# A change to a kernel

A Trainium2 kernel in Tile for eight cores. Each change is traced through the code before it is run; then its result is given, and at the end why.

## The inputs

From the reference program:

~~~python
kernel_name = 'mk_adj_resnorm_d4_adj_r2_c570d3'
~~~

The reference program's inputs, by name, type and shape, before any split over the cores:

~~~text
x: bfloat16 [128, 128, 256]
adj: bfloat16 [128, 128, 128]
L0_gnn_W1: bfloat16 [256, 256]
L0_gnn_b1: bfloat16 [256]
L0_gnn_W2: bfloat16 [256, 256]
L0_gnn_b2: bfloat16 [256]
L0_gnn_W3: bfloat16 [256, 256]
L0_gnn_b3: bfloat16 [256]
L1_gnn_W1: bfloat16 [512, 256]
L1_gnn_b1: bfloat16 [512]
L1_gnn_gamma: bfloat16 [512]
L1_gnn_beta: bfloat16 [512]
L1_gnn_W2: bfloat16 [256, 512]
L1_gnn_b2: bfloat16 [256]
L2_gnn_W_qk: bfloat16 [128, 256]
L2_gnn_W_v: bfloat16 [256, 256]
L3_gnn_Wv: bfloat16 [256, 256]
L3_gnn_bv: bfloat16 [256]
L3_gnn_aw: bfloat16 [512, 1]
L3_gnn_ab: bfloat16 [1]
L3_gnn_Wk: bfloat16 [3, 256, 256]
L3_gnn_bk: bfloat16 [3, 256]
~~~

## The kernel

This version passes the check below.

~~~python
import concourse.bass as bass
from concourse import mybir
from concourse.libnrt import ArmIdentity, PhysicalAddress, get_dma_mask_from_physical
from concourse.masks import make_identity
NCORES = 8
N = 128
F = 256
G = 4
EPS = 1e-5
def input_shard_spec():
    ax = ("core_a", "core_b", "hbm")
    return {"x": (ax, None, None), "adj": (ax, None, None)}
def kernel(tc, ins, outs):
    nc = tc.nc
    bf = mybir.dt.bfloat16
    f32 = mybir.dt.float32
    A = mybir.AluOpType
    AF = mybir.ActivationFunctionType
    AX = mybir.AxisListType
    PSUM = bass.MemoryType.PSUM
    x, adj, out = ins["x"], ins["adj"], outs[0]
    NG = x.shape[0]
    NGRP = NG // G
    node = {}
    for n4 in range(2):
        for k in range(128):
            arm = ArmIdentity(n4 * 128 + k, n=256)
            node[(n4, arm.logical)] = k
    with (
        tc.tile_pool(name="const", bufs=1) as cp,
        tc.tile_pool(name="work", bufs=2) as wp,
        tc.tile_pool(name="dram", bufs=1, space=bass.MemoryType.DRAM) as dp,
        tc.tile_pool(name="psum", bufs=6, space=PSUM) as pp,
        tc.tile_pool(name="psm", bufs=2, space=PSUM) as sp,
    ):
        land = dp.tile([NCORES, NG, N, F], bf, name="land")
        xa = cp.tile([128, NG, F], bf, name="xa")
        an = cp.tile([128, NG, N], bf, name="an")
        w1 = cp.tile([128, 2, F], bf, name="w1")
        w2 = cp.tile([128, 2, F], bf, name="w2")
        w3 = cp.tile([128, 2, F], bf, name="w3")
        lw1 = cp.tile([128, 4, F], bf, name="lw1")
        lw2 = cp.tile([128, 2, 512], bf, name="lw2")
        wqk = cp.tile([128, F], bf, name="wqk")
        wvv = cp.tile([128, 2, F], bf, name="wvv")
        wv3 = cp.tile([128, 2, F], bf, name="wv3")
        wk = cp.tile([128, 3, 2, F], bf, name="wk")
        bk3 = cp.tile([3, F], bf, name="bk3")
        NROW = 256 * 3 + 512 * 3 + 256 + 256 + 512 + 32
        rows = cp.tile([1, NROW], bf, name="rows")
        def ld(dst, src):
            nc.sync.dma_start(out=dst, in_=src)
        def wview(w):
            return w.rearrange("(k p) h -> p k h", p=128)
        for i in range(0, NG, 4):
            ld(an[:, i:i + 4, :], adj[i:i + 4].rearrange("g n m -> n g m"))
            ld(xa[:, i:i + 4, :], x[i:i + 4].rearrange("g n f -> n g f"))
            if i == 0:
                ld(w1[:], wview(ins["L0_gnn_W1"]))
                off = {}
                pos = 0
                for nm, sz in (("L0_gnn_b1", 256), ("L0_gnn_b2", 256), ("L1_gnn_b1", 512), ("L1_gnn_gamma", 512),
                               ("L1_gnn_beta", 512), ("L0_gnn_b3", 256), ("L1_gnn_b2", 256), ("L3_gnn_bv", 256),
                               ("L3_gnn_aw", 512), ("L3_gnn_ab", 1)):
                    src = ins[nm]
                    src = src.rearrange("a b -> (b a)") if len(src.shape) == 2 else src
                    nc.scalar.dma_start(out=rows[0:1, pos:pos + sz], in_=src.rearrange("(o a) -> o a", o=1))
                    off[nm] = pos
                    pos += sz
                ld(w2[:], wview(ins["L0_gnn_W2"]))
                ld(w3[:], wview(ins["L0_gnn_W3"]))
                ld(lw1[:], wview(ins["L1_gnn_W1"]))
                ld(lw2[:], wview(ins["L1_gnn_W2"]))
                ld(wqk[:], ins["L2_gnn_W_qk"][:, :])
                ld(wvv[:], wview(ins["L2_gnn_W_v"]))
                ld(wv3[:], wview(ins["L3_gnn_Wv"]))
                for kk in range(3):
                    ld(wk[:, kk], wview(ins["L3_gnn_Wk"][kk]))
                ld(bk3[:], ins["L3_gnn_bk"][:, :])
        ident = cp.tile([128, 128], bf, name="ident")
        make_identity(nc, ident[:])
        identf = cp.tile([128, 128], f32, name="identf")
        nc.vector.tensor_copy(identf[:], ident[:])
        ones = cp.tile([128, 128], bf, name="ones")
        nc.gpsimd.memset(ones[:], 1.0)
        onesf = cp.tile([128, 1], bf, name="onesf")
        nc.gpsimd.memset(onesf[:], 1.0)
        neghalf = cp.tile([128, G], f32, name="neghalf")
        nc.gpsimd.memset(neghalf[:], -0.5)
        def mm(o, l, r, s, e):
            nc.tensor.matmul(o, l, r, start=s, stop=e)
        def pt(dt=f32, w=512):
            return pp.tile([128, w], dt, name="mm", tag="mm")
        def ptb():
            return pp.tile([128, 1024], bf, name="mmb", tag="mm")
        def ps(w=64):
            return sp.tile([128, 512], f32, name="sm", tag="sm")
        PG = 4
        AT = cp.tile([128, NG, N], bf, name="AT")
        HT = cp.tile([128, NG, N], bf, name="HT")
        PT = cp.tile([128, NG, N], bf, name="PT")
        def prep(i):
            s = slice(i, i + PG)
            p = ptb()
            for g in range(PG):
                nc.tensor.transpose(p[:, g * N:(g + 1) * N], an[:, i + g, :], ident[:])
            nc.vector.tensor_copy(AT[:, s, :].rearrange("p g n -> p (g n)"), p[:, 0:PG * N])
            nc.vector.tensor_scalar(HT[:, s, :].rearrange("p g n -> p (g n)"),
                                    AT[:, s, :].rearrange("p g n -> p (g n)"), 0.0, None, A.not_equal)
            be = wp.tile([128, PG], f32, name="be")
            nc.vector.tensor_reduce(be[:], HT[:, s, :], AX.X, A.add)
            nc.vector.tensor_scalar(be[:], be[:], 1.0, None, A.max)
            nc.vector.reciprocal(be[:], be[:])
            bh = wp.tile([128, PG, N], bf, name="bh")
            nc.gpsimd.tensor_tensor(bh[:], HT[:, s, :], be[:].unsqueeze(2).to_broadcast([128, PG, N]), A.mult)
            sm = ps()
            for g in range(PG):
                mm(sm[:, g:g + 1], HT[:, i + g, :], AT[:, i + g, 0:1], True, True)
            d0 = wp.tile([128, PG], f32, name="d0")
            d1 = wp.tile([128, PG], f32, name="d1")
            dn = wp.tile([128, PG], f32, name="dn")
            nc.vector.tensor_copy(d0[:], sm[:, 0:PG])
            nc.vector.tensor_scalar(d1[:], d0[:], 1e-37, None, A.max)
            nc.vector.reciprocal(d1[:], d1[:])
            nc.vector.scalar_tensor_tensor(dn[:], d0[:], 0.0, d1[:], A.is_gt, A.mult)
            p0 = pt()
            for g in range(PG):
                mm(p0[:, g * N:(g + 1) * N], HT[:, i + g, :], bh[:, g, :], True, True)
            pn = wp.tile([128, PG, N], bf, name="pn")
            nc.vector.tensor_tensor(pn[:], p0[:].rearrange("p (g n) -> p g n", g=PG),
                                    dn[:].unsqueeze(2).to_broadcast([128, PG, N]), A.mult)
            p2 = ptb()
            for g in range(PG):
                nc.tensor.transpose(p2[:, g * N:(g + 1) * N], pn[:, g, :], ident[:])
            nc.scalar.copy(PT[:, s, :].rearrange("p g n -> p (g n)"), p2[:, 0:PG * N])
        def col_prep():
            sm = ps()
            for j in range(18):
                mm(sm[:, j:j + 1], rows[0:1, j * 128:(j + 1) * 128], ones[0:1, 0:1], True, True)
            cols = cp.tile([128, 20], f32, name="cols")
            nc.vector.tensor_copy(cols[:, 0:18], sm[:, 0:18])
            return cols
        def bcast_prep():
            p = pt()
            o = off["L0_gnn_b3"]
            mm(p[:], ones[0:1, :], rows[0:1, o:o + 512], True, True)
            b3 = cp.tile([128, F], bf, name="b3B")
            b2h = cp.tile([128, F], bf, name="b2h")
            nc.scalar.copy(b3[:], p[:, 0:256])
            nc.scalar.mul(b2h[:], p[:, 256:512], 0.5)
            return b3, b2h
        lw1T = cp.tile([128, 2, 512], bf, name="lw1T")
        w2T = cp.tile([128, 4, F], bf, name="w2T")
        gc = cp.tile([128, 4, F], bf, name="gc")
        bw2 = cp.tile([128, F], f32, name="bw2")
        wqkT = cp.tile([128, 2, 128], bf, name="wqkT")
        wvT = cp.tile([128, 2, F], bf, name="wvT")
        a1c = cp.tile([128, 2], bf, name="a1c")
        a2b = cp.tile([128, 2, 128], bf, name="a2b")
        cab = cp.tile([128, 1], f32, name="cab")
        def l1_prep(cols):
            p = ptb()
            for kc in range(2):
                for hc in range(4):
                    nc.tensor.transpose(p[:, kc * 512 + hc * 128: kc * 512 + hc * 128 + 128],
                                        lw1[:, hc, kc * 128:(kc + 1) * 128], ident[:])
            nc.scalar.copy(lw1T[:].rearrange("p k h -> p (k h)"), p[:])
            p = ptb()
            for hc in range(4):
                for jc in range(2):
                    nc.tensor.transpose(p[:, hc * 256 + jc * 128: hc * 256 + jc * 128 + 128],
                                        lw2[:, jc, hc * 128:(hc + 1) * 128], ident[:])
            nc.vector.tensor_copy(w2T[:].rearrange("p k h -> p (k h)"), p[:])
            gt = cp.tile([128, 4, F], bf, name="gt")
            be = cp.tile([128, 4, 128], bf, name="betaB")
            for hc in range(4):
                nc.vector.tensor_scalar(gt[:, hc], w2T[:, hc], cols[:, 8 + hc:9 + hc], None, A.mult)
                nc.vector.tensor_scalar(be[:, hc], ones[:], cols[:, 12 + hc:13 + hc], None, A.mult)
            onem = cp.tile([128, 128], bf, name="onem")
            nc.gpsimd.memset(onem[:], 1.0 / 512)
            p = pt()
            for hc in range(4):
                mm(p[:, 0:256], onem[:], gt[:, hc], hc == 0, hc == 3)
            for hc in range(4):
                mm(p[:, 256:512], be[:, hc], w2T[:, hc], hc == 0, hc == 3)
            for hc in range(4):
                nc.vector.tensor_tensor(gc[:, hc], gt[:, hc], p[:, 0:256], A.subtract)
            nc.vector.tensor_copy(bw2[:], p[:, 256:512])
        def l2_prep():
            p = ptb()
            for kc in range(2):
                nc.tensor.transpose(p[:, kc * 128:(kc + 1) * 128], wqk[:, kc * 128:(kc + 1) * 128], ident[:])
            for kc in range(2):
                for jc in range(2):
                    nc.tensor.transpose(p[:, 256 + kc * 256 + jc * 128: 256 + kc * 256 + jc * 128 + 128],
                                        wvv[:, jc, kc * 128:(kc + 1) * 128], ident[:])
            nc.scalar.copy(wqkT[:].rearrange("p k h -> p (k h)"), p[:, 0:256])
            nc.scalar.copy(wvT[:].rearrange("p k h -> p (k h)"), p[:, 256:768])
        def l3_prep():
            o = off["L3_gnn_aw"]
            p = pt()
            mm(p[:], ones[0:1, :], rows[0:1, o:o + 512], True, True)
            awb = cp.tile([128, 512], f32, name="awb")
            nc.vector.tensor_copy(awb[:], p[:])
            scr = cp.tile([128, 256], f32, name="scr")
            af = cp.tile([128, 4], f32, name="af")
            for kc in range(2):
                for h in range(2):
                    nc.vector.scalar_tensor_tensor(scr[:], wv3[:, kc], 1.0, awb[:, h * 256:(h + 1) * 256],
                                                   A.mult, A.mult, accum_out=af[:, kc * 2 + h:kc * 2 + h + 1])
            for kc in range(2):
                nc.vector.tensor_copy(a1c[:, kc:kc + 1], af[:, kc * 2:kc * 2 + 1])
                nc.vector.tensor_scalar(a2b[:, kc], ones[:], af[:, kc * 2 + 1:kc * 2 + 2], None, A.mult)
            sm = ps()
            ob = off["L3_gnn_bv"]
            oa = off["L3_gnn_ab"]
            mm(sm[:, 0:256], ones[0:1, :], rows[0:1, ob:ob + 256], True, True)
            mm(sm[:, 256:257], ones[0:1, :], rows[0:1, oa:oa + 1], True, True)
            nc.vector.tensor_tensor(scr[:], awb[:, 0:256], awb[:, 256:512], A.add)
            c0 = cp.tile([128, 1], f32, name="c0")
            scr2 = cp.tile([128, 256], f32, name="scr2")
            nc.vector.scalar_tensor_tensor(scr2[:], scr[:], 1.0, sm[:, 0:256], A.mult, A.mult, accum_out=c0[:])
            nc.vector.tensor_tensor(cab[:], c0[:], sm[:, 256:257], A.add)
        def flat(t):
            return t.rearrange("p g f -> p (g f)")
        def cpA(o, i):
            nc.scalar.copy(o, i)
        def cpD(o, i):
            nc.vector.tensor_copy(o, i)
        def reluA(o, i, b):
            nc.scalar.activation(o, i, AF.Relu, bias=b)
        def reluD(o, i, b):
            nc.vector.tensor_scalar(o, i, b, 0.0, A.add, A.max)
        def t2k(name):
            return wp.tile([128, 2, 512], bf, name=name, tag="t2k", bufs=8)
        def gview(t):
            return t.rearrange("p a (b f) -> p (a b) f", b=2)
        def ax(src, rhs, g0, o, eng):
            for kc in range(2):
                p = pt()
                for g in range(G):
                    mm(p[:, g * 128:(g + 1) * 128], src[:, g, kc * 128:(kc + 1) * 128], rhs[:, g0 + g, :], True, True)
                eng[kc](o[:, kc], p[:])
        def xw(xT, wgt, o, eng):
            for h in range(2):
                p = pt()
                for g2 in range(2):
                    g = h * 2 + g2
                    for kc in range(2):
                        mm(p[:, g2 * 256:(g2 + 1) * 256], xT[:, kc, g * N:(g + 1) * N], wgt[:, kc, :], kc == 0, kc == 1)
                eng(h, p)
        def stats(y):
            st = wp.tile([128, G, 6], f32, name="st", bufs=3)
            mv = wp.tile([128, G, 2], f32, name="mv", bufs=3)
            for g in range(G):
                nc.vector.bn_stats(st[:, g], y[:, g])
            for g in range(G):
                nc.vector.bn_aggr(mv[:, g], st[:, g])
            ve = wp.tile([128, G], f32, name="ve", bufs=3)
            rs = wp.tile([128, G], f32, name="rs", bufs=3)
            nm = wp.tile([128, G], f32, name="nm", bufs=3)
            nc.vector.tensor_scalar(ve[:], mv[:, :, 1], EPS, None, A.add)
            nc.gpsimd.tensor_tensor(rs[:], ve[:], neghalf[:], A.pow)
            nc.vector.scalar_tensor_tensor(nm[:], mv[:, :, 0], -1.0, rs[:], A.mult, A.mult)
            return rs, nm
        def norm(y, o, rs, nm):
            for g in range(G):
                nc.gpsimd.tensor_scalar(o[:, g], y[:, g], rs[:, g:g + 1], nm[:, g:g + 1], A.mult, A.add)
        def transpose_x(xt):
            p = ptb()
            for kc in range(2):
                for g in range(G):
                    nc.tensor.transpose(p[:, kc * 512 + g * 128: kc * 512 + g * 128 + 128],
                                        xt[:, g, kc * 128:(kc + 1) * 128], ident[:])
            o = wp.tile([128, 2, 512], bf, name="xT", bufs=3)
            nc.vector.tensor_copy(flat(o[:]), p[:])
            return o
        def newy():
            return wp.tile([128, G, F], f32, name="y", bufs=3)
        def newxo():
            return wp.tile([128, G, F], bf, name="xo", bufs=5)
        def newxb():
            return wp.tile([128, G, F], f32, name="xb", bufs=3)
        def group(qi, cst):
            g0 = qi * G
            cols, b3, b2h = cst["cols"], cst["b3"], cst["b2h"]
            xb = newxb()
            nc.gpsimd.tensor_tensor(xb[:], xa[:, g0:g0 + G, :], b3[:].unsqueeze(1).to_broadcast([128, G, F]), A.add)
            u = t2k("u")
            ax(xa[:, g0:g0 + G, :], AT, g0, u, (cpA, cpD))
            yield
            x1T = t2k("x1T")
            for hc in range(2):
                p = pt()
                for kc in range(2):
                    mm(p[:], w1[:, kc, hc * 128:(hc + 1) * 128], u[:, kc, :], kc == 0, kc == 1)
                (reluA, reluD)[hc](x1T[:, hc], p[:], cols[:, hc:hc + 1])
            yield
            s2 = t2k("s2")
            xw(x1T, w2, s2, lambda h, p: cpA(s2[:, h], p[:]))
            yield
            x2T = t2k("x2T")
            s2g = gview(s2[:])
            for hc in range(2):
                p = pt()
                for g in range(G):
                    mm(p[:, g * 128:(g + 1) * 128], s2g[:, g, hc * 128:(hc + 1) * 128], AT[:, g0 + g, :], True, True)
                (reluA, reluD)[hc](x2T[:, hc], p[:], cols[:, 2 + hc:3 + hc])
            yield
            s3 = t2k("s3")
            xw(x2T, w3, s3, lambda h, p: cpA(s3[:, h], p[:]))
            yield
            y = newy()
            s3g = gview(s3[:])
            for h in range(2):
                p = pt()
                for g2 in range(2):
                    g = h * 2 + g2
                    mm(p[:, g2 * 256:(g2 + 1) * 256], AT[:, g0 + g, :], s3g[:, g], True, True)
                nc.vector.tensor_tensor(flat(y[:, 2 * h:2 * h + 2]), p[:], flat(xb[:, 2 * h:2 * h + 2]), A.add)
            yield
            rs, nm = stats(y)
            yield
            xo = newxo()
            norm(y, xo, rs, nm)
            if qi == 0:
                l1_prep(cols)
            yield
            xb = newxb()
            nc.gpsimd.tensor_tensor(xb[:], xo[:], b2h[:].unsqueeze(1).to_broadcast([128, G, F]), A.add)
            u = t2k("uu")
            ax(xo, PT, g0, u, (cpA, cpD))
            yield
            r = wp.tile([128, 4, 512], bf, name="r")
            r2 = wp.tile([128, 4, 512], bf, name="r2")
            for hc in range(4):
                p = pt()
                for kc in range(2):
                    mm(p[:], lw1T[:, kc, hc * 128:(hc + 1) * 128], u[:, kc, :], kc == 0, kc == 1)
                reluA(r[:, hc], p[:], cols[:, 4 + hc:5 + hc])
                nc.vector.tensor_tensor(r2[:, hc], r[:, hc], r[:, hc], A.mult)
            yield
            z = wp.tile([128, G, F], bf, name="z")
            sm = ps()
            pz = []
            for h in range(2):
                p = pt()
                pz.append(p)
                for g2 in range(2):
                    g = h * 2 + g2
                    for hc in range(4):
                        mm(p[:, g2 * 256:(g2 + 1) * 256], r[:, hc, g * N:(g + 1) * N], gc[:, hc, :], hc == 0, hc == 3)
                    for k, src in ((0, r), (1, r2)):
                        for hc in range(4):
                            mm(sm[:, k * G + g:k * G + g + 1], src[:, hc, g * N:(g + 1) * N], onesf[:], hc == 0, hc == 3)
            t = wp.tile([128, 2, G], f32, name="t")
            nc.vector.tensor_scalar(flat(t[:]), sm[:, 0:2 * G], 1.0 / 512, None, A.mult)
            m2 = wp.tile([128, G], f32, name="m2")
            nc.vector.tensor_tensor(m2[:], t[:, 0], t[:, 0], A.mult)
            nc.vector.scalar_tensor_tensor(m2[:], t[:, 1], EPS, m2[:], A.add, A.subtract)
            nc.vector.tensor_scalar(m2[:], m2[:], EPS, None, A.max)
            rs = wp.tile([128, G], f32, name="rsi")
            nc.gpsimd.tensor_tensor(rs[:], m2[:], neghalf[:], A.pow)
            for g in range(G):
                nc.vector.scalar_tensor_tensor(z[:, g], pz[g // 2][:, (g % 2) * 256:(g % 2) * 256 + 256],
                                               rs[:, g:g + 1], bw2[:], A.mult, A.add)
            yield
            y = newy()
            for h in range(2):
                p = pt()
                for g2 in range(2):
                    g = h * 2 + g2
                    mm(p[:, g2 * 256:(g2 + 1) * 256], PT[:, g0 + g, :], z[:, g], True, True)
                nc.vector.scalar_tensor_tensor(flat(y[:, 2 * h:2 * h + 2]), flat(xb[:, 2 * h:2 * h + 2]), 2.0, p[:],
                                               A.mult, A.add)
            if qi == 0:
                l2_prep()
            yield
            rs, nm = stats(y)
            yield
            xo = newxo()
            norm(y, xo, rs, nm)
            yield
            xT = transpose_x(xo)
            yield
            qk = wp.tile([128, G, 128], bf, name="qk")
            p = pt()
            for g in range(G):
                for kc in range(2):
                    mm(p[:, g * 128:(g + 1) * 128], xT[:, kc, g * N:(g + 1) * N], wqkT[:, kc, :], kc == 0, kc == 1)
            cpA(flat(qk[:]), p[:])
            yield
            sm = ps()
            for g in range(G):
                mm(sm[:, g * 64:(g + 1) * 64], AT[:, g0 + g, :], qk[:, g, 64:128], True, True)
            wv = wp.tile([128, G], f32, name="wv")
            wscr = wp.tile([128, 64], f32, name="wscr")
            for g in range(G):
                nc.vector.scalar_tensor_tensor(wscr[:], sm[:, g * 64:(g + 1) * 64], 0.125, qk[:, g, 0:64],
                                               A.mult, A.mult, accum_out=wv[:, g:g + 1])
            if qi == 0:
                l3_prep()
            yield
            sm = ps()
            nc.tensor.transpose(sm[0:G, 0:128], wv[:], identf[:])
            mx = wp.tile([G, 4], f32, name="mx")
            nc.vector.tensor_reduce(mx[:, 0:1], sm[0:G, 0:128], AX.X, A.max, negate=True)
            e = wp.tile([G, 128], f32, name="e")
            nc.scalar.activation(e[:], sm[0:G, 0:128], AF.Exp, bias=mx[:, 0:1], accum_out=mx[:, 1:2])
            nc.vector.reciprocal(mx[:, 2:3], mx[:, 1:2])
            nc.vector.tensor_scalar(e[:], e[:], mx[:, 2:3], None, A.mult)
            yield
            sm = ps()
            mm(sm[:, 0:G], e[:], identf[0:G, 0:G], True, True)
            at = wp.tile([128, G], f32, name="at")
            nc.vector.tensor_copy(at[:], sm[:, 0:G])
            y = newy()
            def evy2(h, p):
                for g2 in range(2):
                    g = h * 2 + g2
                    nc.vector.scalar_tensor_tensor(y[:, g], p[:, g2 * 256:(g2 + 1) * 256], at[:, g:g + 1], xo[:, g],
                                                   A.mult, A.add)
            xw(xT, wvT, y, evy2)
            yield
            rs, nm = stats(y)
            yield
            xo = newxo()
            norm(y, xo, rs, nm)
            yield
            xT = transpose_x(xo)
            yield
            p = pt()
            for kc in range(2):
                mm(p[:], a2b[:, kc, :], xT[:, kc, :], kc == 0, kc == 1)
            sm = ps()
            for g in range(G):
                for kc in range(2):
                    mm(sm[:, g:g + 1], xT[:, kc, g * N:(g + 1) * N], a1c[:, kc:kc + 1], kc == 0, kc == 1)
            sj = wp.tile([128, G], f32, name="sj")
            nc.vector.tensor_scalar(sj[:], sm[:, 0:G], cab[:, 0:1], None, A.add)
            sj2 = wp.tile([128, G], f32, name="sj2")
            nc.vector.tensor_scalar(sj2[:], sj[:], 0.2, None, A.mult)
            ea = wp.tile([128, G, N], bf, name="ea")
            eb = wp.tile([128, G, N], bf, name="eb")
            for g in range(G):
                nc.scalar.activation(ea[:, g], p[:, g * N:(g + 1) * N], AF.Exp, bias=sj[:, g:g + 1])
                nc.scalar.activation(eb[:, g], p[:, g * N:(g + 1) * N], AF.Exp, bias=sj2[:, g:g + 1], scale=0.2)
            al = wp.tile([128, G, N], bf, name="al")
            nc.vector.tensor_tensor(flat(al[:]), flat(ea[:]), flat(eb[:]), A.max)
            nc.vector.tensor_tensor(al[:], al[:], AT[:, g0:g0 + G, :], A.mult)
            y2 = t2k("y2")
            xw(xT, wk[:, 2], y2, lambda h, p: cpA(y2[:, h], p[:]))
            yield
            sm = ps()
            for g in range(G):
                mm(sm[:, g:g + 1], al[:, g], onesf[:], True, True)
            rr = wp.tile([128, G], f32, name="rr")
            nc.vector.tensor_scalar(rr[:], sm[:, 0:G], 1e-12, None, A.add)
            nc.vector.reciprocal(rr[:], rr[:])
            rb = wp.tile([128, G], bf, name="rb")
            nc.vector.tensor_copy(rb[:], rr[:])
            yield
            p = pt()
            for g in range(G):
                mm(p[:, g * N:(g + 1) * N], rb[:, g:g + 1].to_broadcast([128, 128]), ident[:], True, True)
            tt = wp.tile([128, G, N], bf, name="tt")
            nc.vector.tensor_tensor(flat(tt[:]), flat(al[:]), p[:], A.mult)
            yield
            y1 = t2k("y1")
            y2g = gview(y2[:])
            for h in range(2):
                p = pt()
                for g2 in range(2):
                    g = h * 2 + g2
                    po = p[:, g2 * 256:(g2 + 1) * 256]
                    for kc in range(2):
                        mm(po, xT[:, kc, g * N:(g + 1) * N], wk[:, 1, kc, :], kc == 0, False)
                    mm(po, tt[:, g], y2g[:, g], False, True)
                cpA(y1[:, h], p[:])
            yield
            y = newy()
            y1g = gview(y1[:])
            for h in range(2):
                p = pt()
                for g2 in range(2):
                    g = h * 2 + g2
                    po = p[:, g2 * 256:(g2 + 1) * 256]
                    mm(po, ones[0:3, :], bk3[:], True, False)
                    for kc in range(2):
                        mm(po, xT[:, kc, g * N:(g + 1) * N], wk[:, 0, kc, :], False, False)
                    mm(po, tt[:, g], y1g[:, g], False, True)
                nc.vector.scalar_tensor_tensor(flat(y[:, 2 * h:2 * h + 2]), p[:], 0.0, flat(xo[:, 2 * h:2 * h + 2]),
                                               A.max, A.add)
            yield
            rs, nm = stats(y)
            yield
            of = wp.tile([128, G, F], bf, name="of")
            norm(y, of, rs, nm)
            send(qi, of)
        def send(qi, of):
            g0 = qi * G
            for arm in tc.SwitchCoreId([mybir.EngineType.Pool, mybir.EngineType.SP], n=256):
                me = arm.logical % 8
                base = arm.logical - me
                n4 = int(arm) // 128
                if me == 0:
                    cc.wait_entry_barrier(synchronizes=[])
                    nc.sync.dma_start(out=out[g0:g0 + G].rearrange("g n f -> n g f"), in_=of[:])
                    tot = 0
                    for r in range(1, 8):
                        src = node[(n4, base + r)]
                        tot += bin(get_dma_mask_from_physical(src, int(arm) % 128)).count("1")
                    cc.wait_inc(cc.sems[qi], tot, acquire=[land[:]])
                    nc.sync.dma_start(
                        out=out.rearrange("(r q) n f -> r q (n f)", r=8)[1:8, g0:g0 + G],
                        in_=land[1:8, g0:g0 + G].rearrange("r q n f -> r q (n f)"))
                else:
                    dst = node[(n4, base)]
                    pa = PhysicalAddress.from_phys(dst, node_id=n4)
                    cc.remote_dma(land[me, g0:g0 + G].rearrange("g n f -> n g f"), of[:], remote_sem=cc.sems[qi],
                                  pid=pa.pnc, routing_id=pa.rid,
                                  dma_engine_mask=get_dma_mask_from_physical(int(arm) % 128, dst))
        with tc.collective(replica_groups=[list(range(8))], shared_outs=[land[:]], sems=NGRP) as cc:
            cst = {}
            prep(0)
            cst["cols"] = col_prep()
            cst["b3"], cst["b2h"] = bcast_prep()
            SKEW = 2
            gens = []
            step = 0
            while True:
                if step % SKEW == 0 and step // SKEW < NGRP:
                    qi = step // SKEW
                    if qi:
                        prep(qi * G)
                    gens.append(group(qi, cst))
                live = []
                for gnr in gens:
                    try:
                        next(gnr)
                        live.append(gnr)
                    except StopIteration:
                        pass
                gens = live
                step += 1
                if not gens:
                    break
~~~

## The check

Each version is built for the chip and then run in the instruction-level simulator with its race detector on. The run must end, and the outputs must be finite and agree with the reference within bounds. A version can fail by a data race, a semaphore race, a deadlock, NaN or inf, wrong values, a read of memory that it has not written, or a refusal by the build. The simulator fills memory that was never written with NaN and refuses most reads of bytes that still belong to an earlier tile. Tile gives a tile its slot at its first write; tiles of one tag take their slots in the order in which the code first writes them, while other ready work may be reordered; a deadlock over slots is found when the kernel is built.

## Change 1, to the kernel above

~~~diff
--- before.py
+++ after.py
@@ -33,7 +33,8 @@
         tc.tile_pool(name="psum", bufs=6, space=PSUM) as pp,
         tc.tile_pool(name="psm", bufs=2, space=PSUM) as sp,
     ):
-        land = dp.tile([NCORES, NG, N, F], bf, name="land")
+        land = dp.tile([NCORES, NG // 2, N, F], bf, name="land")
+        lands = cp.tile([128, NCORES - 1, NG // 2, F], bf, name="lands")
         xa = cp.tile([128, NG, F], bf, name="xa")
         an = cp.tile([128, NG, N], bf, name="an")
         w1 = cp.tile([128, 2, F], bf, name="w1")
@@ -52,31 +53,34 @@
             nc.sync.dma_start(out=dst, in_=src)
         def wview(w):
             return w.rearrange("(k p) h -> p k h", p=128)
-        for i in range(0, NG, 4):
+        off = {}
+        pos = 0
+        for nm, sz in (("L0_gnn_b1", 256), ("L0_gnn_b2", 256), ("L1_gnn_b1", 512), ("L1_gnn_gamma", 512),
+                       ("L1_gnn_beta", 512), ("L0_gnn_b3", 256), ("L1_gnn_b2", 256), ("L3_gnn_bv", 256),
+                       ("L3_gnn_aw", 512), ("L3_gnn_ab", 1)):
+            src = ins[nm]
+            src = src.rearrange("a b -> (b a)") if len(src.shape) == 2 else src
+            nc.scalar.dma_start(out=rows[0:1, pos:pos + sz], in_=src.rearrange("(o a) -> o a", o=1))
+            off[nm] = pos
+            pos += sz
+        def ldq(i):
             ld(an[:, i:i + 4, :], adj[i:i + 4].rearrange("g n m -> n g m"))
             ld(xa[:, i:i + 4, :], x[i:i + 4].rearrange("g n f -> n g f"))
-            if i == 0:
-                ld(w1[:], wview(ins["L0_gnn_W1"]))
-                off = {}
-                pos = 0
-                for nm, sz in (("L0_gnn_b1", 256), ("L0_gnn_b2", 256), ("L1_gnn_b1", 512), ("L1_gnn_gamma", 512),
-                               ("L1_gnn_beta", 512), ("L0_gnn_b3", 256), ("L1_gnn_b2", 256), ("L3_gnn_bv", 256),
-                               ("L3_gnn_aw", 512), ("L3_gnn_ab", 1)):
-                    src = ins[nm]
-                    src = src.rearrange("a b -> (b a)") if len(src.shape) == 2 else src
-                    nc.scalar.dma_start(out=rows[0:1, pos:pos + sz], in_=src.rearrange("(o a) -> o a", o=1))
-                    off[nm] = pos
-                    pos += sz
-                ld(w2[:], wview(ins["L0_gnn_W2"]))
-                ld(w3[:], wview(ins["L0_gnn_W3"]))
-                ld(lw1[:], wview(ins["L1_gnn_W1"]))
-                ld(lw2[:], wview(ins["L1_gnn_W2"]))
-                ld(wqk[:], ins["L2_gnn_W_qk"][:, :])
-                ld(wvv[:], wview(ins["L2_gnn_W_v"]))
-                ld(wv3[:], wview(ins["L3_gnn_Wv"]))
-                for kk in range(3):
-                    ld(wk[:, kk], wview(ins["L3_gnn_Wk"][kk]))
-                ld(bk3[:], ins["L3_gnn_bk"][:, :])
+        ldq(0)
+        ld(w1[:], wview(ins["L0_gnn_W1"]))
+        ldq(4)
+        ld(w2[:], wview(ins["L0_gnn_W2"]))
+        ldq(8)
+        ld(w3[:], wview(ins["L0_gnn_W3"]))
+        ldq(12)
+        ld(lw1[:], wview(ins["L1_gnn_W1"]))
+        ld(lw2[:], wview(ins["L1_gnn_W2"]))
+        ld(wqk[:], ins["L2_gnn_W_qk"][:, :])
+        ld(wvv[:], wview(ins["L2_gnn_W_v"]))
+        ld(wv3[:], wview(ins["L3_gnn_Wv"]))
+        for kk in range(3):
+            ld(wk[:, kk], wview(ins["L3_gnn_Wk"][kk]))
+        ld(bk3[:], ins["L3_gnn_bk"][:, :])
         ident = cp.tile([128, 128], bf, name="ident")
         make_identity(nc, ident[:])
         identf = cp.tile([128, 128], f32, name="identf")
@@ -85,8 +89,20 @@
         nc.gpsimd.memset(ones[:], 1.0)
         onesf = cp.tile([128, 1], bf, name="onesf")
         nc.gpsimd.memset(onesf[:], 1.0)
-        neghalf = cp.tile([128, G], f32, name="neghalf")
-        nc.gpsimd.memset(neghalf[:], -0.5)
+        epst = cp.tile([128, 1], f32, name="epst")
+        nc.gpsimd.memset(epst[:], EPS)
+        nhalf = cp.tile([128, G], f32, name="nhalf")
+        nc.gpsimd.memset(nhalf[:], -0.5)
+        omean = cp.tile([128, 128], bf, name="omean")
+        nc.gpsimd.memset(omean[:], 1.0 / 256)
+        def rstd(rs, var, eps, act):
+            lv = wp.tile([128, G], f32, name="lv")
+            if act:
+                nc.scalar.activation(lv[:], var, AF.Sqrt, bias=eps)
+                nc.vector.reciprocal(rs, lv[:])
+            else:
+                nc.vector.tensor_scalar(lv[:], var, EPS, None, A.add)
+                nc.gpsimd.tensor_tensor(rs, lv[:], nhalf[:], A.pow)
         def mm(o, l, r, s, e):
             nc.tensor.matmul(o, l, r, start=s, stop=e)
         def pt(dt=f32, w=512):
@@ -104,22 +120,25 @@
             p = ptb()
             for g in range(PG):
                 nc.tensor.transpose(p[:, g * N:(g + 1) * N], an[:, i + g, :], ident[:])
-            nc.vector.tensor_copy(AT[:, s, :].rearrange("p g n -> p (g n)"), p[:, 0:PG * N])
+            nc.scalar.copy(AT[:, s, :].rearrange("p g n -> p (g n)"), p[:, 0:PG * N])
+            hn = wp.tile([128, PG, N], bf, name="hn")
+            nc.vector.tensor_scalar(hn[:].rearrange("p g n -> p (g n)"),
+                                    an[:, s, :].rearrange("p g n -> p (g n)"), 0.0, None, A.not_equal)
             nc.vector.tensor_scalar(HT[:, s, :].rearrange("p g n -> p (g n)"),
                                     AT[:, s, :].rearrange("p g n -> p (g n)"), 0.0, None, A.not_equal)
             be = wp.tile([128, PG], f32, name="be")
-            nc.vector.tensor_reduce(be[:], HT[:, s, :], AX.X, A.add)
-            nc.vector.tensor_scalar(be[:], be[:], 1.0, None, A.max)
+            sm = ps()
+            for g in range(PG):
+                mm(sm[:, g:g + 1], hn[:, g], onesf[:], True, True)
+                mm(sm[:, PG + g:PG + g + 1], HT[:, i + g, :], AT[:, i + g, 0:1], True, True)
+            nc.vector.tensor_scalar(be[:], sm[:, 0:PG], 1.0, None, A.max)
             nc.vector.reciprocal(be[:], be[:])
             bh = wp.tile([128, PG, N], bf, name="bh")
             nc.gpsimd.tensor_tensor(bh[:], HT[:, s, :], be[:].unsqueeze(2).to_broadcast([128, PG, N]), A.mult)
-            sm = ps()
-            for g in range(PG):
-                mm(sm[:, g:g + 1], HT[:, i + g, :], AT[:, i + g, 0:1], True, True)
             d0 = wp.tile([128, PG], f32, name="d0")
             d1 = wp.tile([128, PG], f32, name="d1")
             dn = wp.tile([128, PG], f32, name="dn")
-            nc.vector.tensor_copy(d0[:], sm[:, 0:PG])
+            nc.vector.tensor_copy(d0[:], sm[:, PG:2 * PG])
             nc.vector.tensor_scalar(d1[:], d0[:], 1e-37, None, A.max)
             nc.vector.reciprocal(d1[:], d1[:])
             nc.vector.scalar_tensor_tensor(dn[:], d0[:], 0.0, d1[:], A.is_gt, A.mult)
@@ -147,7 +166,10 @@
             b3 = cp.tile([128, F], bf, name="b3B")
             b2h = cp.tile([128, F], bf, name="b2h")
             nc.scalar.copy(b3[:], p[:, 0:256])
-            nc.scalar.mul(b2h[:], p[:, 256:512], 0.5)
+            bm = cp.tile([128, 1], f32, name="bm")
+            nc.vector.tensor_reduce(bm[:], p[:, 256:512], AX.X, A.add)
+            nc.vector.tensor_scalar(bm[:], bm[:], 1.0 / 256, None, A.mult)
+            nc.vector.tensor_scalar(b2h[:], p[:, 256:512], bm[:, 0:1], 0.5, A.subtract, A.mult)
             return b3, b2h
         lw1T = cp.tile([128, 2, 512], bf, name="lw1T")
         w2T = cp.tile([128, 4, F], bf, name="w2T")
@@ -158,7 +180,16 @@
         a1c = cp.tile([128, 2], bf, name="a1c")
         a2b = cp.tile([128, 2, 128], bf, name="a2b")
         cab = cp.tile([128, 1], f32, name="cab")
+        def centre(w, c, n):
+            p = pt()
+            for jc in range(2):
+                mm(p[:, 0:n], omean[:], w[:, jc, :], jc == 0, jc == 1)
+            for jc in range(2):
+                nc.vector.tensor_tensor(c[:, jc, :], w[:, jc, :], p[:, 0:n], A.subtract)
+        lw2c = cp.tile([128, 2, 512], bf, name="lw2c")
+        wvc = cp.tile([128, 2, F], bf, name="wvc")
         def l1_prep(cols):
+            centre(lw2, lw2c, 512)
             p = ptb()
             for kc in range(2):
                 for hc in range(4):
@@ -169,7 +200,7 @@
             for hc in range(4):
                 for jc in range(2):
                     nc.tensor.transpose(p[:, hc * 256 + jc * 128: hc * 256 + jc * 128 + 128],
-                                        lw2[:, jc, hc * 128:(hc + 1) * 128], ident[:])
+                                        lw2c[:, jc, hc * 128:(hc + 1) * 128], ident[:])
             nc.vector.tensor_copy(w2T[:].rearrange("p k h -> p (k h)"), p[:])
             gt = cp.tile([128, 4, F], bf, name="gt")
             be = cp.tile([128, 4, 128], bf, name="betaB")
@@ -187,13 +218,14 @@
                 nc.vector.tensor_tensor(gc[:, hc], gt[:, hc], p[:, 0:256], A.subtract)
             nc.vector.tensor_copy(bw2[:], p[:, 256:512])
         def l2_prep():
+            centre(wvv, wvc, 256)
             p = ptb()
             for kc in range(2):
                 nc.tensor.transpose(p[:, kc * 128:(kc + 1) * 128], wqk[:, kc * 128:(kc + 1) * 128], ident[:])
             for kc in range(2):
                 for jc in range(2):
                     nc.tensor.transpose(p[:, 256 + kc * 256 + jc * 128: 256 + kc * 256 + jc * 128 + 128],
-                                        wvv[:, jc, kc * 128:(kc + 1) * 128], ident[:])
+                                        wvc[:, jc, kc * 128:(kc + 1) * 128], ident[:])
             nc.scalar.copy(wqkT[:].rearrange("p k h -> p (k h)"), p[:, 0:256])
             nc.scalar.copy(wvT[:].rearrange("p k h -> p (k h)"), p[:, 256:768])
         def l3_prep():
@@ -249,45 +281,56 @@
                     for kc in range(2):
                         mm(p[:, g2 * 256:(g2 + 1) * 256], xT[:, kc, g * N:(g + 1) * N], wgt[:, kc, :], kc == 0, kc == 1)
                 eng(h, p)
-        def stats(y):
+        def stats(y, act):
             st = wp.tile([128, G, 6], f32, name="st", bufs=3)
             mv = wp.tile([128, G, 2], f32, name="mv", bufs=3)
             for g in range(G):
                 nc.vector.bn_stats(st[:, g], y[:, g])
             for g in range(G):
                 nc.vector.bn_aggr(mv[:, g], st[:, g])
-            ve = wp.tile([128, G], f32, name="ve", bufs=3)
-            rs = wp.tile([128, G], f32, name="rs", bufs=3)
-            nm = wp.tile([128, G], f32, name="nm", bufs=3)
-            nc.vector.tensor_scalar(ve[:], mv[:, :, 1], EPS, None, A.add)
-            nc.gpsimd.tensor_tensor(rs[:], ve[:], neghalf[:], A.pow)
+            rs = wp.tile([128, G], f32, name="rs", bufs=4)
+            nm = wp.tile([128, G], f32, name="nm", bufs=4)
+            rstd(rs[:], mv[:, :, 1], epst[:, 0:1], act)
             nc.vector.scalar_tensor_tensor(nm[:], mv[:, :, 0], -1.0, rs[:], A.mult, A.mult)
             return rs, nm
+        def stats0(y, act):
+            ss = wp.tile([128, G], f32, name="ss", bufs=3)
+            junk = wp.tile([128, F], bf, name="junk")
+            for g in range(G):
+                nc.scalar.activation(junk[:], y[:, g], AF.Square, scale=1.0 / 16, accum_out=ss[:, g:g + 1])
+            rs = wp.tile([128, G], f32, name="rs", bufs=4)
+            rstd(rs[:], ss[:], epst[:, 0:1], act)
+            return rs, None
         def norm(y, o, rs, nm):
             for g in range(G):
-                nc.gpsimd.tensor_scalar(o[:, g], y[:, g], rs[:, g:g + 1], nm[:, g:g + 1], A.mult, A.add)
+                if nm is None:
+                    nc.gpsimd.tensor_scalar(o[:, g], y[:, g], rs[:, g:g + 1], 1.0, A.mult, A.mult)
+                else:
+                    nc.gpsimd.tensor_scalar(o[:, g], y[:, g], rs[:, g:g + 1], nm[:, g:g + 1], A.mult, A.add)
         def transpose_x(xt):
             p = ptb()
             for kc in range(2):
                 for g in range(G):
                     nc.tensor.transpose(p[:, kc * 512 + g * 128: kc * 512 + g * 128 + 128],
                                         xt[:, g, kc * 128:(kc + 1) * 128], ident[:])
-            o = wp.tile([128, 2, 512], bf, name="xT", bufs=3)
+            o = wp.tile([128, 2, 512], bf, name="xT", bufs=4)
             nc.vector.tensor_copy(flat(o[:]), p[:])
             return o
         def newy():
-            return wp.tile([128, G, F], f32, name="y", bufs=3)
+            return wp.tile([128, G, F], bf, name="y", bufs=4)
         def newxo():
-            return wp.tile([128, G, F], bf, name="xo", bufs=5)
+            return wp.tile([128, G, F], bf, name="xo", bufs=8)
         def newxb():
-            return wp.tile([128, G, F], f32, name="xb", bufs=3)
+            return wp.tile([128, G, F], bf, name="xb", bufs=3)
         def group(qi, cst):
             g0 = qi * G
             cols, b3, b2h = cst["cols"], cst["b3"], cst["b2h"]
-            xb = newxb()
-            nc.gpsimd.tensor_tensor(xb[:], xa[:, g0:g0 + G, :], b3[:].unsqueeze(1).to_broadcast([128, G, F]), A.add)
+            def mkxb():
+                t = newxb()
+                nc.gpsimd.tensor_tensor(t[:], xa[:, g0:g0 + G, :], b3[:].unsqueeze(1).to_broadcast([128, G, F]), A.add)
+                return t
             u = t2k("u")
-            ax(xa[:, g0:g0 + G, :], AT, g0, u, (cpA, cpD))
+            ax(xa[:, g0:g0 + G, :], AT, g0, u, (cpA, cpA))
             yield
             x1T = t2k("x1T")
             for hc in range(2):
@@ -307,6 +350,7 @@
                     mm(p[:, g * 128:(g + 1) * 128], s2g[:, g, hc * 128:(hc + 1) * 128], AT[:, g0 + g, :], True, True)
                 (reluA, reluD)[hc](x2T[:, hc], p[:], cols[:, 2 + hc:3 + hc])
             yield
+            xb = mkxb()
             s3 = t2k("s3")
             xw(x2T, w3, s3, lambda h, p: cpA(s3[:, h], p[:]))
             yield
@@ -319,19 +363,19 @@
                     mm(p[:, g2 * 256:(g2 + 1) * 256], AT[:, g0 + g, :], s3g[:, g], True, True)
                 nc.vector.tensor_tensor(flat(y[:, 2 * h:2 * h + 2]), p[:], flat(xb[:, 2 * h:2 * h + 2]), A.add)
             yield
-            rs, nm = stats(y)
+            rs, nm = stats(y, True)
             yield
             xo = newxo()
             norm(y, xo, rs, nm)
             if qi == 0:
                 l1_prep(cols)
             yield
+            u = t2k("uu")
+            ax(xo, PT, g0, u, (cpA, cpA))
+            yield
             xb = newxb()
             nc.gpsimd.tensor_tensor(xb[:], xo[:], b2h[:].unsqueeze(1).to_broadcast([128, G, F]), A.add)
-            u = t2k("uu")
-            ax(xo, PT, g0, u, (cpA, cpD))
-            yield
-            r = wp.tile([128, 4, 512], bf, name="r")
+            r = wp.tile([128, 4, 512], bf, name="r", bufs=3)
             r2 = wp.tile([128, 4, 512], bf, name="r2")
             for hc in range(4):
                 p = pt()
@@ -340,7 +384,7 @@
                 reluA(r[:, hc], p[:], cols[:, 4 + hc:5 + hc])
                 nc.vector.tensor_tensor(r2[:, hc], r[:, hc], r[:, hc], A.mult)
             yield
-            z = wp.tile([128, G, F], bf, name="z")
+            z = wp.tile([128, G, F], bf, name="z", bufs=3)
             sm = ps()
             pz = []
             for h in range(2):
@@ -357,10 +401,10 @@
             nc.vector.tensor_scalar(flat(t[:]), sm[:, 0:2 * G], 1.0 / 512, None, A.mult)
             m2 = wp.tile([128, G], f32, name="m2")
             nc.vector.tensor_tensor(m2[:], t[:, 0], t[:, 0], A.mult)
-            nc.vector.scalar_tensor_tensor(m2[:], t[:, 1], EPS, m2[:], A.add, A.subtract)
-            nc.vector.tensor_scalar(m2[:], m2[:], EPS, None, A.max)
+            nc.vector.tensor_tensor(m2[:], t[:, 1], m2[:], A.subtract)
+            nc.vector.tensor_scalar(m2[:], m2[:], 0.0, EPS, A.max, A.add)
             rs = wp.tile([128, G], f32, name="rsi")
-            nc.gpsimd.tensor_tensor(rs[:], m2[:], neghalf[:], A.pow)
+            rstd(rs[:], m2[:], 0.0, True)
             for g in range(G):
                 nc.vector.scalar_tensor_tensor(z[:, g], pz[g // 2][:, (g % 2) * 256:(g % 2) * 256 + 256],
                                                rs[:, g:g + 1], bw2[:], A.mult, A.add)
@@ -376,14 +420,14 @@
             if qi == 0:
                 l2_prep()
             yield
-            rs, nm = stats(y)
+            rs, nm = stats0(y, True)
             yield
             xo = newxo()
             norm(y, xo, rs, nm)
             yield
             xT = transpose_x(xo)
             yield
-            qk = wp.tile([128, G, 128], bf, name="qk")
+            qk = wp.tile([128, G, 128], bf, name="qk", bufs=3)
             p = pt()
             for g in range(G):
                 for kc in range(2):
@@ -393,7 +437,7 @@
             sm = ps()
             for g in range(G):
                 mm(sm[:, g * 64:(g + 1) * 64], AT[:, g0 + g, :], qk[:, g, 64:128], True, True)
-            wv = wp.tile([128, G], f32, name="wv")
+            wv = wp.tile([128, G], f32, name="wv", bufs=4)
             wscr = wp.tile([128, 64], f32, name="wscr")
             for g in range(G):
                 nc.vector.scalar_tensor_tensor(wscr[:], sm[:, g * 64:(g + 1) * 64], 0.125, qk[:, g, 0:64],
@@ -403,9 +447,9 @@
             yield
             sm = ps()
             nc.tensor.transpose(sm[0:G, 0:128], wv[:], identf[:])
-            mx = wp.tile([G, 4], f32, name="mx")
+            mx = wp.tile([G, 4], f32, name="mx", bufs=4)
             nc.vector.tensor_reduce(mx[:, 0:1], sm[0:G, 0:128], AX.X, A.max, negate=True)
-            e = wp.tile([G, 128], f32, name="e")
+            e = wp.tile([G, 128], f32, name="e", bufs=4)
             nc.scalar.activation(e[:], sm[0:G, 0:128], AF.Exp, bias=mx[:, 0:1], accum_out=mx[:, 1:2])
             nc.vector.reciprocal(mx[:, 2:3], mx[:, 1:2])
             nc.vector.tensor_scalar(e[:], e[:], mx[:, 2:3], None, A.mult)
@@ -422,7 +466,7 @@
                                                    A.mult, A.add)
             xw(xT, wvT, y, evy2)
             yield
-            rs, nm = stats(y)
+            rs, nm = stats0(y, False)
             yield
             xo = newxo()
             norm(y, xo, rs, nm)
@@ -445,7 +489,7 @@
             for g in range(G):
                 nc.scalar.activation(ea[:, g], p[:, g * N:(g + 1) * N], AF.Exp, bias=sj[:, g:g + 1])
                 nc.scalar.activation(eb[:, g], p[:, g * N:(g + 1) * N], AF.Exp, bias=sj2[:, g:g + 1], scale=0.2)
-            al = wp.tile([128, G, N], bf, name="al")
+            al = wp.tile([128, G, N], bf, name="al", bufs=4)
             nc.vector.tensor_tensor(flat(al[:]), flat(ea[:]), flat(eb[:]), A.max)
             nc.vector.tensor_tensor(al[:], al[:], AT[:, g0:g0 + G, :], A.mult)
             y2 = t2k("y2")
@@ -457,13 +501,13 @@
             rr = wp.tile([128, G], f32, name="rr")
             nc.vector.tensor_scalar(rr[:], sm[:, 0:G], 1e-12, None, A.add)
             nc.vector.reciprocal(rr[:], rr[:])
-            rb = wp.tile([128, G], bf, name="rb")
+            rb = wp.tile([128, G], bf, name="rb", bufs=3)
             nc.vector.tensor_copy(rb[:], rr[:])
             yield
             p = pt()
             for g in range(G):
                 mm(p[:, g * N:(g + 1) * N], rb[:, g:g + 1].to_broadcast([128, 128]), ident[:], True, True)
-            tt = wp.tile([128, G, N], bf, name="tt")
+            tt = wp.tile([128, G, N], bf, name="tt", bufs=4)
             nc.vector.tensor_tensor(flat(tt[:]), flat(al[:]), p[:], A.mult)
             yield
             y1 = t2k("y1")
@@ -492,47 +536,63 @@
                 nc.vector.scalar_tensor_tensor(flat(y[:, 2 * h:2 * h + 2]), p[:], 0.0, flat(xo[:, 2 * h:2 * h + 2]),
                                                A.max, A.add)
             yield
-            rs, nm = stats(y)
+            rs, nm = stats(y, False)
             yield
             of = wp.tile([128, G, F], bf, name="of")
             norm(y, of, rs, nm)
-            send(qi, of)
-        def send(qi, of):
-            g0 = qi * G
+            yield
+            send(of, 0, g0, G)
+        sends = []
+        def send(of, q0, g0, ng):
+            k = len(sends)
+            sends.append(k)
+            late = g0 >= NG // 2
+            l0 = g0 - NG // 2 if late else g0
             for arm in tc.SwitchCoreId([mybir.EngineType.Pool, mybir.EngineType.SP], n=256):
                 me = arm.logical % 8
                 base = arm.logical - me
                 n4 = int(arm) // 128
                 if me == 0:
-                    cc.wait_entry_barrier(synchronizes=[])
-                    nc.sync.dma_start(out=out[g0:g0 + G].rearrange("g n f -> n g f"), in_=of[:])
+                    if k == 0:
+                        cc.wait_entry_barrier(synchronizes=[])
+                    nc.sync.dma_start(out=out[g0:g0 + ng].rearrange("g n f -> n g f"), in_=of[:, q0:q0 + ng])
                     tot = 0
                     for r in range(1, 8):
                         src = node[(n4, base + r)]
                         tot += bin(get_dma_mask_from_physical(src, int(arm) % 128)).count("1")
-                    cc.wait_inc(cc.sems[qi], tot, acquire=[land[:]])
-                    nc.sync.dma_start(
-                        out=out.rearrange("(r q) n f -> r q (n f)", r=8)[1:8, g0:g0 + G],
-                        in_=land[1:8, g0:g0 + G].rearrange("r q n f -> r q (n f)"))
+                    if late:
+                        cc.wait_inc(cc.sems[k], tot, acquire=[lands[:, :, l0:l0 + ng, :]])
+                        for g in range(ng):
+                            nc.sync.dma_start(
+                                out=out.rearrange("(r q) n f -> n r q f", r=8)[:, 1:8, g0 + g],
+                                in_=lands[:, :, l0 + g, :])
+                    else:
+                        cc.wait_inc(cc.sems[k], tot, acquire=[land[:, l0:l0 + ng]])
+                        nc.sync.dma_start(
+                            out=out.rearrange("(r q) n f -> r q (n f)", r=8)[1:8, g0:g0 + ng],
+                            in_=land[1:8, l0:l0 + ng].rearrange("r q n f -> r q (n f)"))
                 else:
                     dst = node[(n4, base)]
                     pa = PhysicalAddress.from_phys(dst, node_id=n4)
-                    cc.remote_dma(land[me, g0:g0 + G].rearrange("g n f -> n g f"), of[:], remote_sem=cc.sems[qi],
-                                  pid=pa.pnc, routing_id=pa.rid,
+                    if late:
+                        to = lands[:, me - 1, l0:l0 + ng, :]
+                    else:
+                        to = land[me, l0:l0 + ng].rearrange("g n f -> n g f")
+                    cc.remote_dma(to, of[:, q0:q0 + ng], remote_sem=cc.sems[k], pid=pa.pnc, routing_id=pa.rid,
                                   dma_engine_mask=get_dma_mask_from_physical(int(arm) % 128, dst))
-        with tc.collective(replica_groups=[list(range(8))], shared_outs=[land[:]], sems=NGRP) as cc:
+        with tc.collective(replica_groups=[list(range(8))], shared_outs=[land[:], lands[:]], sems=NGRP) as cc:
             cst = {}
             prep(0)
             cst["cols"] = col_prep()
             cst["b3"], cst["b2h"] = bcast_prep()
-            SKEW = 2
+            for qi in range(1, NGRP):
+                prep(qi * G)
+            SKEW = 1
             gens = []
             step = 0
             while True:
                 if step % SKEW == 0 and step // SKEW < NGRP:
                     qi = step // SKEW
-                    if qi:
-                        prep(qi * G)
                     gens.append(group(qi, cst))
                 live = []
                 for gnr in gens:
~~~

### Trace

1. Hunks in order.
- `land` shrinks to `[8, NG//2, N, F]`; a new SBUF tile `lands` is `[128, 7, NG//2, F]`.
- The loads are reordered into `ldq`; row offsets are built first.
- `neghalf` becomes `nhalf`; `epst`, `omean` and `rstd` are new.
- `prep` copies `AT` on ScalarE and gets degrees by matmul into `sm[:, 0:4]`, with d0 in columns 4 to 7.
- `b2h` is centred; `centre` makes `lw2c` and `wvc`.
- `stats0` is new; `norm` gets a form without `nm`; y and xb become bf16; buffer counts change.
- `xb` is created later, the L1 variance is reworded, and there is one more yield before `send`.
- `send` splits early and late halves; the root's arm calls `cc.wait_entry_barrier` only at k == 0.
- All preps run first and `SKEW` is 1.

2. Sizes. `ldq(0), 4, 8, 12` cover NG = 16, so NGRP = 4. Does everything fit?
- const pool: lands 28672, xa 8192, an 4096, w1-3 3072, lw1+lw2 4096, wqk 512, wvv+wv3 2048, wk 3072, bk3 512, rows 6720, giving 60992.
- ident/identf/ones/omean 1280, AT/HT/PT 12288, b3B+b2h 1024, lw1T/w2T/gc 6144, bw2+wqkT+wvT+a2b 3072, lw2c+wvc 3072, gt+betaB+onem 3328, awb/scr/scr2 4096, giving 95296. Small tiles padded to 32 B add 352: 95648.
- work pool: bh, pn, hn 6144; t2k 16384; xT 8192; y 8192; xo 16384; xb 6144; r 12288; r2 8192; z 6144; qk 3072; wscr 512; e 2048; ea+eb 4096; al 4096; tt 4096; of 4096; junk 1024, giving 111104. Small tiles add 1856: 112960.
- Total 208608 B. The Trainium skill's SBUF page leaves about 208 KiB (212992 B) after the descriptor scratch. It fits with about 4,200 B over. PSUM is 6 + 2 = 8 banks, exactly full as before.

3. Loads. Every weight is still loaded once. `off` and `pos` are filled before use; row sizes sum to 3329 ≤ 3360. b3 and L1 b2 remain adjacent, so `rows[0:1, o:o + 512]` gets both.

4. Degrees in `prep`. The old `be` summed `HT[m, g, n]` over n, which is the column degree of m. The new `mm(sm[:, g:g+1], hn[:, g], onesf[:])` sums `adj[n, m] != 0` over partitions n into partition m: the same number. Could the eight start=True matmuls in one bank damage each other? The PSUM page says first_mm clears bits, not data, and each column is one matmul, so nothing later accumulates onto it. `d0` reads `sm[:, PG:2*PG]`, the moved columns.

5. Centring. `lw2` has output features on its partitions and jc. `omean` (1/256) over both jc chunks gives the mean over 256 outputs, broadcast to all partitions. `w[:, jc, :] - p[:, 0:n]` removes it; n = 512 fits one bank. The transposes read `lw2c` and `wvc`, written just before. `b2h` = (b − mean)·0.5, with mean from a 256-wide reduce times 1/256. It has one PSUM tensor input and one pointer scalar: legal.

6. Is dropping the mean valid in `stats0`? For L1, y = 2·(xo + b2h) + P·z. xo comes from a full norm, b2h is centred, and z's weights `gc` and `bw2` derive from the centred `w2T`; `gt` minus its h mean keeps the output mean at zero. For L2, y = at·(x·wvT) + xo, with wvT centred and xo mean free. Both hold up to bf16 rounding. L0 and L3 keep `stats`, needed because of relu and raw x.

7. Square with scale 1/16 gives y²/256; the sum over 256 is the variance. The accumulator is f32 `ss`; `junk` is never read. Sqrt with `epst`, then VectorE reciprocal, is rstd. For L1, `m2` is max(var, 0) + EPS, strictly positive before Sqrt with bias 0.0. The pow form adds EPS first. The GpSimd operands in `norm` are all SBUF. No NaN source appears.

8. Slots with SKEW 1. Number the stages 0 to 29; group q runs stage s−q at step s, older groups first. A deadlock needs a tile first written before the last access of the tile n earlier in its tag.
- xb (3): second use written at 9, read at 11. Steps 9, 10, 11 hold g0, g1, g2, and at 11 g0's read comes before g2's write. g3 at 12 follows g1's read. First use 4 to 5 ends at step 8.
- xT (4): written at 14, read to 18: g0 to g3 at 14 to 17. The next use starts at step 21, after g0's read at 18; g3's at 24 follows its read at 21. The last use (21 to 26) holds exactly four.
- xo (8): 7-9, 13-18, 20-26. The twelve tiles start at 7 to 10, 13 to 16, 20 to 23; the ninth needs the first, done at 9.

9. Others.
- y (4): each use lasts two steps, at most three live; the next starts 4 or more after its end.
- t2k (8): early tiles live one step; step t+1 allocates while at most four older are live, making five. y2 22 to 25 and y1 25 to 26 make at most five.
- r2 (2): g0 reads at step 10 before g1 writes. r, z and qk (3) live one step.
- wv, e: one step. al 22-24, tt 24-26: three live with 4 slots. rb one step. rs and nm one step with 4 slots.
- of (2): g0 sent at step 29 before g1's norm there.
- PSUM: at most two pp tiles are held at once (`pz`); each `sm` is read within its stage, and `l3_prep` needs another only after `wscr` has read the first. No cycle.

10. Preparation timing. `l1_prep` traces at step 7, used at 9; `l2_prep` at 11, used at 15; `l3_prep` at 16, used at 22. All preps precede AT and PT use.

11. Send. k = 0..3 with four semaphores. k = 0, 1: g0 = 0, 4 in `land`, l0 = 0, 4. k = 2, 3: g0 = 8, 12, late, l0 = 0, 4 in `lands`. Sender me writes `lands[:, me - 1, l0:l0+4, :]`, shape [128, 4, 256], same as `of`. The root writes `out` slots r = 1..7 from indices 0..6, shapes [128, 7, 256] on both sides. No bytes are shared between k's, and partitions stay in dim 0.

12. Semaphores. `tot` and the masks are computed as before, one remote DMA per sender per k, each on its own semaphore, so no increment can meet another wait. `acquire` now names slices that cover those then read. `land[1:8, ...]` lies inside its acquire.

13. Is one `wait_entry_barrier` enough? The entry barrier concerns entering the collective, which happens once; later switches on Pool and SP come after the first send. How remote_dma waits for the peer is not printed. `lands` is named in `shared_outs` and is the only occupant of its const slot, so no earlier tile's bytes are at risk. No crossbar transpose is in flight, so the remote-write hang condition is not met.

14. Precision. y and xb in bf16 add about 2^-9 relative error per layer beside values already held as bf16 in xo; renormalising keeps it small. The check's bound is not printed.

15. Weighing. Nothing traced fails. The riskiest access is the remote write to SBUF `lands`, closed by `cc.wait_inc(cc.sems[k], tot, acquire=[lands[:, :, l0:l0 + ng, :]])`. Residual risks are the margin of about 4,200 B, the single barrier and bf16 error. The forecast is a pass.

Verdict before the run: it passes the check (chance of passing: 77 in 100).

### Result

The version passed the check.

## Why change 1 passed

A near version deadlocked:

~~~text
concourse.bass_interp.DeadlockException: Deadlock detected!
Tile xT_1851 (needed by I-1852, InstTensorCopy from kernel.py::315) is waiting for a slot of tag 'xT' (without tag= or offset=, a tile's tag is its name) of pool 'work' (bufs=3); all of that tag's slots are held by xT_1611, xT_1698, xT_1776.
If the tiles on a line above must be live at the same time, raise bufs= for their tag or give some of them another tag.
Core 0, ins I-1888, InstMatmult from kernel.py::105 deadlocked waiting for instruction I-1852, InstTensorCopy from kernel.py::315 to complete in instruction I-1888
[cut]
~~~

From that version to this one (the hunks that bear on the fault; 20 others are left out):

~~~diff
--- before.py
+++ after.py
@@ -312,18 +314,20 @@
                     nc.tensor.transpose(p[:, kc * 512 + g * 128: kc * 512 + g * 128 + 128],
                                         xt[:, g, kc * 128:(kc + 1) * 128], ident[:])
-            o = wp.tile([128, 2, 512], bf, name="xT", bufs=3)
+            o = wp.tile([128, 2, 512], bf, name="xT", bufs=4)
             nc.vector.tensor_copy(flat(o[:]), p[:])
             return o
         def newy():
-            return wp.tile([128, G, F], f32, name="y", bufs=3)
+            return wp.tile([128, G, F], bf, name="y", bufs=4)
         def newxo():
-            return wp.tile([128, G, F], bf, name="xo", bufs=5)
+            return wp.tile([128, G, F], bf, name="xo", bufs=8)
         def newxb():
-            return wp.tile([128, G, F], f32, name="xb", bufs=3)
+            return wp.tile([128, G, F], bf, name="xb", bufs=3)
         def group(qi, cst):
             g0 = qi * G
             cols, b3, b2h = cst["cols"], cst["b3"], cst["b2h"]
-            xb = newxb()
-            nc.gpsimd.tensor_tensor(xb[:], xa[:, g0:g0 + G, :], b3[:].unsqueeze(1).to_broadcast([128, G, F]), A.add)
+            def mkxb():
+                t = newxb()
+                nc.gpsimd.tensor_tensor(t[:], xa[:, g0:g0 + G, :], b3[:].unsqueeze(1).to_broadcast([128, G, F]), A.add)
+                return t
             u = t2k("u")
             ax(xa[:, g0:g0 + G, :], AT, g0, u, (cpA, cpA))
~~~

The easiest break was slots at `SKEW = 1`. Counting yields from stage 0, group q runs stage s−q at step s. An xT tile is written at stage 14 and last read by `xw(xT, wvT, y, evy2)` at stage 18. The second is written at 21 and last read at 26 by the `wk[:, 0, kc, :]` matmuls. With NGRP = 4, the first uses are written at steps 14 to 17 while group 0's read is traced at 18. The second uses are written at 21 to 24 while group 0's read is traced at 26. Each time four tiles overlap, and the first set's last read (21) leaves room for the second.

The line that holds this is `o = wp.tile([128, 2, 512], bf, name="xT", bufs=4)`. The near version had `bufs=3`, and its message says so: xT_1851 waits while xT_1611, xT_1698 and xT_1776 hold all slots. Those are likely one round's groups 0 to 2; the message does not say which round, nor which `mm` I-1888 is. The rule is that a tile keeps its slot until its last access, here a read, and comes from Tile's behaviour; the message shows which tiles hold the slots. Bytes fit too: 208608 of about 212,800. That build deadlock reached no chip, and the pass proves nothing about one.

The trace in hindsight. The forecast was right. Step 8 decided it: xT live for stages 14 to 18 and 21 to 26, four groups each time, four slots. Recounting confirms 95648 + 112960 = 208608 bytes, with about 4,200 to spare, and 3329 row elements against 3360. The result settles the doubts on the single entry barrier, on SBUF `lands` as a remote target and on bf16 y and xb, for the simulator and its bounds only. Step 13 left the peer wait inside `remote_dma` to unprinted lines, and step 14 lacked the error bound. Step 12 leaned on `acquire=` holding the later reads, which the tools' source confirms.

To carry over. When the skew between software-pipelined groups is reduced, count for each pool tag how many groups hold a tile between its first write and its last access in trace order, and compare that with `bufs`. Then add up SBUF again, because the extra buffers use the margin.
